# A change to a kernel

A Trainium2 kernel in raw Bass. Each change is traced through the code before it is run; then its result is given, and at the end why.

## The inputs

From the reference program:

~~~python
kernel_name = 'mk_recurrent_d2_jaxref_r8_50f9f7'
~~~

The reference program's inputs, by name, type and shape:

~~~text
L0_attn_x: float32 [8, 256, 256]
L0_attn_W_qkv: float32 [256, 768]
L0_attn_W_o: float32 [256, 256]
L0_ffn_W1: float32 [1024, 256]
L0_ffn_W2: float32 [256, 1024]
L0_ffn_W3: float32 [1024, 256]
L1_attn_wq: float32 [2048, 256]
L1_attn_wk: float32 [2048, 256]
L1_attn_wv: float32 [2048, 256]
L1_attn_wo: float32 [256, 2048]
L1_attn_q_norm_w: float32 [128]
L1_attn_k_norm_w: float32 [128]
L1_attn_rope_cos: float32 [256, 64]
L1_attn_rope_sin: float32 [256, 64]
L1_ffn_gate_w: float32 [16, 256]
L1_ffn_gate_b: float32 [16]
L1_ffn_w1_shared: float32 [256, 176]
L1_ffn_w2_shared: float32 [176, 256]
L1_ffn_w3_shared: float32 [256, 176]
L1_ffn_w1_routed: float32 [16, 256, 176]
L1_ffn_w2_routed: float32 [16, 176, 256]
L1_ffn_w3_routed: float32 [16, 256, 176]
~~~

## The kernel

This version passes the check below. Parts that the changes do not touch are left out, as marked.

~~~python
import concourse.bass as bass
from concourse import mybir
from contextlib import ExitStack
import math
F32 = mybir.dt.float32
F32R = mybir.dt.float32r
I32 = mybir.dt.int32
BF16 = mybir.dt.bfloat16
ALU = mybir.AluOpType
ACT = mybir.ActivationFunctionType
AX = mybir.AxisListType
P = 128
NB, T, D = 8, 256, 256
TT, KD = T // P, D // P
# ... lines 15 to 20 left out
NJ = FF // P
H1, E1 = 16, 128
# ... lines 23 to 30 stand in the diff
GROUP = 4
NG1 = (NTILE + GROUP - 1) // GROUP
# ... lines 33 to 38 stand in the diff
    ctx = ExitStack()
    with ctx:
        def sem(name):
            return ctx.enter_context(nc.semaphore(name))
        def sb(name, shape, dt=F32, stack=ctx):
            return stack.enter_context(nc.sbuf_tensor(name, shape, dt))
        banks = [ctx.enter_context(nc.psum_tensor(f"bank{i}", [P, 512], F32)) for i in range(2)]
        six = ctx.enter_context(nc.psum_tensor("six", [P, 6, 512], F32))
        trio, more = six[:, 0:3, :], six[:, 3:6, :]
        xs_all = sb("x_all", [P, NT, D])
# ... lines 49 to 59 left out
        def region(start, end):
            at = [start]
            def put(name, shape, dt=F32):
                size = math.prod(shape[1:]) * (2 if dt == BF16 else 4)
                t = nc.alloc_sbuf_tensor_at(name, shape, dt, offset=at[0])
                at[0] += (size + 31) // 32 * 32
                assert at[0] <= end, (name, at[0], end)
                return t
            return put
        LOW, XT_END, LATE, TOP = 52224, 52224 + 3 * 16384, 193536, 229344
        ATT_END = 32768
        raw = region(LOW - 16384, LOW)("raw", [P, 2, 2048])
        sa = region(LOW - 16384, LOW)
        had_h, had_l = sa("had_h", [P, NJ // 2, 2 * D], F32R), sa("had_l", [P, NJ // 2, 2 * D], F32R)
        sa = region(LOW, LATE)
        wqk_h, wqk_l = sa("wqk_h", [P, KD, 4 * P], F32R), sa("wqk_l", [P, KD, 4 * P], F32R)
        qkc = sa("qkc", [P, 4, T])
# ... lines 77 to 82 stand in the diff
        w2_a = sa("w2_a", [P, NJ * D])
# ... lines 84 to 88 left out
        xn0 = sa("xn0", [P, 2, TT, D])
# ... lines 90 to 92 left out
        zeros = sa("zeros", [P, 2 * D])
        sa = region(XT_END + ATT_END, LATE)
# ... lines 95 to 113 left out
        gate_bias, before = sa("gate_bias", [P, NE]), sa("before", [P, NE, NE])
# ... lines 115 to 126 left out
        sc = region(LOW, XT_END)
        xT1h, xT1l = sc("xT1h", [P, KD, NB * T], F32R), sc("xT1l", [P, KD, NB * T], F32R)
        g1 = sc("g1", [P, NT, D])
        own_h, own_l = (part[:, :, (NB - 1) * T:NB * T] for part in (xT1h, xT1l))
# ... lines 131 to 144 stand in the diff
        bw = ((bw0_h, bw0_l), (bw1_h, bw1_l))
# ... lines 146 to 155 left out
        sbb = region(LATE + 4 * 4096, TOP)
        yg = sbb("yg", [P, 2, TOPK, D])
# ... lines 158 to 168 stand in the diff
        consts_made, pow_made = sem("consts_made"), sem("pow_made")
        wa_hi, wa_lo = sem("wa_hi"), sem("wa_lo")
        fw_step, fw_lo, fw_done, w2_hi, w2_lo = (sem(n) for n in (
            "fw_step", "fw_lo", "fw_done", "w2_hi", "w2_lo"))
        xT0_ps, qk0_ps, v0_ps, s0_ps, nmaxT_ps, sT0_ps, y0_ps, yT0_ps, o0_ps, up_ps, down_ps = (sem(n) for n in (
            "xT0_ps", "qk0_ps", "v0_ps", "s0_ps", "nmaxT_ps", "sT0_ps", "y0_ps", "yT0_ps", "o0_ps", "up_ps",
            "down_ps"))
        yt0_sb, yq0_ps = sem("yt0_sb"), sem("yq0_ps")
        xT1_ps, lgT_ps, lg_ps, pos_ps = (sem(n) for n in ("xT1_ps", "lgT_ps", "lg_ps", "pos_ps"))
        xT0h_sb, qk_sb, qB_sb, v0_sb, exp0, yT0h_sb, th0_sb, hidh_sb = (sem(n) for n in (
            "xT0h_sb", "qk_sb", "qB_sb", "v0_sb", "exp0", "yT0h_sb", "th0_sb", "hidh_sb"))
        qk_spread = [sem("qk_spread0"), sem("qk_spread1")]
        thf_sb, xT1h_sb, lgT_sb, rth_sb = (sem(n) for n in ("thf_sb", "xT1h_sb", "lgT_sb", "rth_sb"))
        xT1_stored = sem("xT1_stored")
        xT1_loaded = [sem(f"xT1_loaded{b}") for b in range(NB - 1)]
        st0_sb, mv0_sb, ve0_sb, rs0_sb, xn0_sb = (sem(n) for n in ("st0_sb", "mv0_sb", "ve0_sb", "rs0_sb", "xn0_sb"))
        st1_sb, mv1_sb, ve1_sb, rs1_sb, xn1_sb = (sem(n) for n in ("st1_sb", "mv1_sb", "ve1_sb", "rs1_sb", "xn1_sb"))
        xT0l_sb, xT1l_sb, max0, z0_sb, hid_sb, hidl_sb = (sem(n) for n in (
            "xT0l_sb", "xT1l_sb", "max0", "z0_sb", "hid_sb", "hidl_sb"))
        rden0_sb, y0_sb, yT0l_sb, gf_sb, sgf_sb, x1_sb, route, slot_sb = (sem(n) for n in (
            "rden0_sb", "y0_sb", "yT0l_sb", "gf_sb", "sgf_sb", "x1_sb", "route", "slot_sb"))
        cells_cleared, slots_sb = sem("cells_cleared"), sem("slots_sb")
        cells_sent = [sem("cells_sent_even"), sem("cells_sent_odd")]
        qk1_ps, v1_ps, qT1_ps, kT1_ps, s1_ps, y1_ps, yT1_ps, o1_ps = (sem(n) for n in (
            "qk1_ps", "v1_ps", "qT1_ps", "kT1_ps", "s1_ps", "y1_ps", "yT1_ps", "o1_ps"))
        xs_sb, sq_sb, v1_sb, qT1_sb, tanh1, exp1, yT1h_sb, bw_hi = (sem(n) for n in (
            "xs_sb", "sq_sb", "v1_sb", "qT1_sb", "tanh1", "exp1", "yT1h_sb", "bw_hi"))
# ... lines 196 to 205 stand in the diff
        xT_sb, h2_sb, u2_sb, th2_sb, z2_sb, zT_sb, y2_sb = (sem(n) for n in (
            "xT_sb", "h2_sb", "u2_sb", "th2_sb", "z2_sb", "zT_sb", "y2_sb"))
# ... lines 208 to 221 stand in the diff
            eng.wait_ge(s, value)
        A_LOADS = 1
        def raw_ready(eng, n):
            eng.wait_ge(raw_loaded[n % 2], 16 * (n // 2 + 1))
# ... lines 226 to 235 left out
        hadamard, stairs32 = y0[:, 0, 0:P], y0[:, 1, :].rearrange("p (s k) -> p s k", s=2)
        block = ctx.enter_context(nc.Block())
        @block.sync
        def _(sp):
            sp.dma_start(xs_all[:, 0:TT, :], x[0].rearrange("(t p) d -> p t d", p=P)).then_inc(x0_loaded, 16)
            sp.dma_start(ident[:], ident_c).then_inc(ident_loaded, 16)
            sp.dma_start(q_row[:], q_row_c).then_inc(ident_loaded, 16)
            sp.dma_start(wqk_full[:].rearrange("p k c -> p (k c)"), pack_qk).then_inc(qk_loaded, 16)
            sp.dma_start(wvo_full[:], pack_vo).then_inc(vo_loaded, 16)
# ... lines 245 to 247 left out
                      .then_inc(ffn_loaded[n], 16)
# ... lines 249 to 256 stand in the diff
                for h in range(GH):
# ... lines 258 to 261 left out
            sp.wait_ge(consts_loaded, 16 * N_CONST)
# ... lines 263 to 275 left out
            def clear_cells(b):
                sp.wait_ge(pow_made, 5)
                after(sp, cells_cleared, 16 * b)
                sp.dma_start(rows_dram.rearrange("(e c p q) d -> c p e (q d)", e=NE + 1, c=NB, p=P)[b],
                             zeros[:].unsqueeze(1).to_broadcast([P, NE + 1, 2 * D])).then_inc(cells_cleared, 16)
            clear_cells(0)
            sp.wait_ge(fw_lo, 1)
            sp.dma_start(xs_all[:, NT // 2:NT, :],
# ... lines 284 to 291 stand in the diff
                sp.wait_ge(xT1l_sb, b + 1)
                for s, part in enumerate((xT1h_c, xT1l_c)):
                    sp.dma_start(xT1_dram[s, b],
                                 part[:].bitcast(F32).rearrange("p k t -> p (k t)")).then_inc(xT1_stored, 16)
# ... lines 296 to 306 stand in the diff
            sp.wait_ge(up_ps, NJ * last)
            for part in qk_spread:
                sp.wait_ge(part, 16 * GH * NB)
            sp.wait_ge(xT1_stored, 32 * (last - 1))
            for b in range(last - 1):
                load_norm(b, 0)
# ... lines 313 to 338 stand in the diff
                return nc.values_load_multi_w_load_instructions(
# ... lines 340 to 347 stand in the diff
                load_rows(j, j, c[j])
            for g in range(1, NG1 + 2):
                first = max(0, GROUP * (g - 2))
                c = cells(first, min(NTILE, GROUP * (g + 1)) - first)
# ... lines 352 to 359 stand in the diff
                    sp.wait_ge(bw_hi, 4 * (2 * w + n + 1))
                    sp.wait_ge(bw_lo, 4 * (2 * w + n + 1))
                    half = (A_LOADS + n) % 2
                    sp.dma_start(raw[:, half, :], pack_attn[bass.ds(2 * w + n + 2, 1)].rearrange("a p n -> p (a n)"))\
                      .then_inc(raw_loaded[half], 16)
# ... lines 365 to 370 left out
        def _(pe):
# ... lines 372 to 676 left out
            pe.wait_ge(ident_loaded, 32)
# ... lines 678 to 693 left out
            def shared_up(m):
# ... lines 695 to 698 left out
                w = [v[:].rearrange("p (k c) -> p k c", k=KD) for v in (sh_h, sh_l)]
# ... lines 700 to 704 left out
            def rows_T(i, j):
                pe.wait_ge(xg_loaded[j], 16 * (i // GROUP + 1))
                after(pe, xTl_sb, i - 1)
                for k in range(KD):
                    last = pe.transpose(six[:, j % 2, k * P:(k + 1) * P], xg[:, j, k * P:(k + 1) * P], ident[:])
                last.then_inc(xg_ps, 1)
# ... lines 711 to 722 stand in the diff
            def hidden_T(m, r):
                pe.wait_ge(z2_sb, m + 1)
                after(pe, zT_sb, m - 1)
# ... lines 726 to 741 stand in the diff
                    logits_T(t, six[:, 1, :], (own_h, own_l))
# ... lines 743 to 750 left out
                    tables_T(six[:, 0, :])
# ... lines 752 to 758 stand in the diff
                    hidden_T(m - 1, (m - 1) % 2)
            pe.wait_ge(tables_made, 1)
            expert_of = experts_of_tiles(mybir.EngineType.PE)
            pe.wait_ge(rth_sb, NB)
# ... lines 763 to 775 stand in the diff
            hidden_T(m - 1, (m - 1) % 2)
            expert_down(m - 1, (m - 1) % 2, expert_of(NTILE - 1))
# ... lines 778 to 858 left out
            def unit_pair(w, first):
                for i in range(2 * NB):
# ... lines 861 to 863 left out
                    after(pe, v1_sb, n)
# ... lines 865 to 871 stand in the diff
                            pe.wait_ge(yT1l_sb, n - 2)
# ... lines 873 to 876 left out
                    if not first or i >= 2:
                        mix1(n - 2, i - 2)
                    pe.wait_ge(xs_sb, 2 * n + 2)
                    if not first or i >= 3:
                        project_o(n - 3, i - 3)
                    if not first or i >= 1:
# ... lines 883 to 905 left out
        def _(act):
            def qk_hi(n):
                act.wait_ge(qk_loaded, 16)
                act.activation(qk_half(wqk_h, n), qk_half(wqk_full, n), ACT.Copy).then_inc(wa_hi, 1)
            def vo_hi():
                act.wait_ge(vo_loaded, 16)
                act.activation(wvo_h[:], wvo_full[:], ACT.Copy).then_inc(wa_hi, 1)
            def norm_T0(b):
                act.wait_ge(xT0_ps, b + 1)
                act.activation(xT0h[b % 2][:].rearrange("p k t -> p (k t)"), norm_bank(b), ACT.Copy).then_inc(xT0h_sb, 1)
# ... lines 916 to 927 left out
            def heads_T(b, g):
                act.wait_ge(y0_ps, 4 * b + g + 1)
                after(act, yq0_ps, 4 * b + g - 1)
                act.activation(yt0[:, g % 2, :], six[:, 4, 0:T], ACT.Copy).then_inc(yt0_sb, 1)
            def out_T(b):
                act.wait_ge(yT0_ps, b + 1)
                act.activation(yT0h[:].rearrange("p k t -> p (k t)"), banks[0][:, :], ACT.Copy).then_inc(yT0h_sb, 1)
# ... lines 935 to 939 left out
            def hidden_hi(b, j):
                act.wait_ge(hid_sb, 8 * b + j + 1)
                after(act, down_ps, 8 * b + j - 3)
                act.activation(hid_h[:, j % 4, :], hid[:, j % 2, :], ACT.Copy).then_inc(hidh_sb, 1)
# ... lines 944 to 947 left out
            def norm_T1(b, bank):
# ... lines 949 to 951 left out
                act.activation(xT1h_c[:].rearrange("p k t -> p (k t)"), bank, ACT.Copy).then_inc(xT1h_sb, 1)
            def norm_T1_last(b, bank):
                act.wait_ge(xT1_ps, b + 1)
                act.activation(own_h, bank.rearrange("p (k t) -> p k t", k=KD), ACT.Copy).then_inc(xT1h_sb, 1)
            def logits_T(b, bank):
                act.wait_ge(lgT_ps, b + 1)
                act.activation(lgT[:], bank[:, 0:T], ACT.Copy).then_inc(lgT_sb, 1)
# ... lines 959 to 962 left out
            def ffn_hi(w, full, n):
                act.wait_ge(ffn_loaded[n], 32)
                act.activation(ffn_half(w, n), ffn_half(full, n), ACT.Copy).then_inc(wa_hi, 1)
            def hadamard_hi():
                act.wait_ge(fw_step, 2)
                act.activation(had_h[:].rearrange("p j d -> p (j d)"),
                               xs_all[:, NT // 2:NT, :].rearrange("p t d -> p (t d)"), ACT.Copy).then_inc(w2_hi, 1)
            def down_hi(i):
                act.wait_ge(fw_done, i + 1)
                act.activation(w2_h[:, 2 * i:2 * i + 2, :].rearrange("p j d -> p (j d)"), HAD_BANK[i],
                               ACT.Copy, scale=0.25 * float(FF) ** -0.5).then_inc(w2_hi, 1)
            def values(b, par, bank=banks[1][:, :]):
                act.wait_ge(v0_ps, b + 1)
# ... lines 976 to 981 stand in the diff
                hidden_hi(0, 0)
# ... lines 983 to 991 left out
                down_hi(0)
# ... lines 993 to 1012 left out
            def batch(b, par, final):
# ... lines 1014 to 1018 left out
# ... lines 1019 to 1027 stand in the diff
                hidden_hi(b, 0)
# ... lines 1029 to 1072 left out
            def shared_tanh(m):
# ... lines 1074 to 1076 left out
                act.activation(th2[:, r, :], o[:, 0:HE], ACT.Tanh, scale=0.5).then_inc(th2_sb, 1)
            def shared_hidden_T(m, r):
                act.wait_ge(z2_ps, m + 1)
                after(act, down2_ps, m - 1)
                act.activation(zT[:, r, :, :].rearrange("p c t -> p (c t)"), six[:, 2 + r, 0:2 * P], ACT.Copy)\
                   .then_inc(zT_sb, 1)
            def expert_linear(m, r):
                act.wait_ge(up2_ps, m + 1)
                act.wait_ge(z2_sb, m - 1)
                act.activation(h2[:, r, :], banks[r][:, HE:2 * HE], ACT.Copy).then_inc(h2_sb, 1)
            def expert_tanh(m, r):
                act.wait_ge(u2_sb, m + 1)
                act.activation(th2[:, r, :], banks[r][:, 0:HE], ACT.Tanh, scale=0.5).then_inc(th2_sb, 1)
            def rows_T(i, r):
                act.wait_ge(xg_ps, i + 1)
                after(act, up2_ps, NS + i - 1)
                act.activation(xTh[:, r, :, :].rearrange("p k t -> p (k t)"), six[:, r, 0:KD * P], ACT.Copy).then_inc(xT_sb, 1)
# ... lines 1094 to 1102 stand in the diff
                    act.wait_ge(raw_loaded[raw_half], (v - par) * 8 + 16 * ((A_LOADS + par) // 2 + 1))
                    after(act, o1_ps, NB * (v - 1))
                c = slice(512 * q, 512 * q + 512)
                act.activation(bw[par][0][:, c], raw[:, raw_half, c], ACT.Copy).then_inc(bw_hi, 1)
            for m in range(NS):
                if m == 3:
                    logits_T(t, six[:, 1, :])
                if m == NS - 2:
                    act.wait_ge(tables_made, 1)
                    expert_of = experts_of_tiles(mybir.EngineType.Activation)
# ... lines 1113 to 1117 left out
                if m >= 2:
# ... lines 1119 to 1125 stand in the diff
            rows_T(0, 0)
            rows_T(1, 1)
            for i in range(NTILE):
                m = NS + i
                expert_linear(m, m % 2)
                if i < NTILE - 2:
                    up_parts(i + 2, i % 2)
                    rows_T(i + 2, i % 2)
# ... lines 1134 to 1141 stand in the diff
                act.wait_ge(rstd_sb, n + 1)
# ... lines 1143 to 1153 left out
            def step(n, i, first, last_unit, next_unit, final):
                def live(lag):
                    return not first or i >= lag
                for tt in range(TT):
# ... lines 1158 to 1160 left out
                    act.activation(xs[:, i % 2, tt, :, :, :].rearrange("p s h e -> p (s h e)"), banks[tt][:, :],
                                   ACT.Copy).then_inc(xs_sb, 1)
                act.wait_ge(v1_ps, n + 1)
                if first and i == 0:
                    act.wait_ge(pow_made, N_POW + 7)
                act.activation(v1[:, i % 4, :, :, 0:E1], banks[0][:, :].rearrange("p (t h e) -> p t h e", t=TT, h=2),
                               ACT.Copy).then_inc(v1_sb, 1)
# ... lines 1168 to 1209 left out
        def _(dve):
# ... lines 1211 to 1216 left out
            def lo(out, full, hi):
                return dve.tensor_tensor(out=out, in0=full, in1=f32(hi), op=ALU.subtract)
# ... lines 1219 to 1311 left out
            def router(b, part, bank=banks[1]):
# ... lines 1313 to 1354 left out
                if part == 6:
# ... lines 1356 to 1358 left out
                    dve.tensor_copy(slots_all[:, bass.ds(TT * b, TT), :], r_slot4[:]).then_inc(slots_sb, 1)
            def qk_lo(n):
                dve.wait_ge(wa_hi, n + 1)
                lo(qk_half(wqk_l, n), qk_half(wqk_full, n), qk_half(wqk_h, n)).then_inc(wa_lo, 1)
            def vo_lo():
                dve.wait_ge(wa_hi, 3)
                lo(wvo_l[:], wvo_full[:], wvo_h[:]).then_inc(wa_lo, 1)
            def ffn_lo(count, wl, full, wh, n):
                dve.wait_ge(wa_hi, count)
                lo(ffn_half(wl, n), ffn_half(full, n), ffn_half(wh, n)).then_inc(wa_lo, 1)
            def hadamard_lo():
                dve.wait_ge(w2_hi, 1)
                lo(had_l[:].rearrange("p j d -> p (j d)"), xs_all[:, NT // 2:NT, :].rearrange("p t d -> p (t d)"),
                   had_h[:].rearrange("p j d -> p (j d)")).then_inc(fw_lo, 1)
            def down_lo(i):
                dve.wait_ge(w2_hi, i + 2)
                c = slice(2 * i, 2 * i + 2)
                dve.scalar_tensor_tensor(out=w2_l[:, c, :].rearrange("p j d -> p (j d)"), in0=HAD_BANK[i],
                                         scalar=0.25 * float(FF) ** -0.5,
# ... lines 1378 to 1384 stand in the diff
                dve.wait_ge(x_loaded, 16 * N_X)
                dve.tensor_tensor(out=strict_b[:], in0=tri_mul[:], in1=ident[:], op=ALU.subtract)
# ... lines 1387 to 1425 left out
            def batch(b, final):
# ... lines 1427 to 1455 left out
                    stats(b + 2, st0, mv0, ve0, st0_sb, mv0_sb, ve0_sb)
# ... lines 1457 to 1464 stand in the diff
                heads_out(b, 2)
# ... lines 1466 to 1492 left out
            dve.wait_ge(consts_loaded, 16 * N_CONST)
# ... lines 1494 to 1498 left out
            dve.wait_ge(later_loaded, 16 * N_LATER)
# ... lines 1500 to 1503 left out
            def unit_lo(v, par, q):
# ... lines 1505 to 1507 left out
                lo(bw[par][1][:, c], raw[:, half, c], bw[par][0][:, c]).then_inc(bw_lo, 1)
# ... lines 1509 to 1532 left out
            def tables_row(bank):
                dve.wait_ge(tile_rows, 1)
                dve.tensor_copy(tile_row[0:1, :], bank[0:1, 0:NG1 * GROUP + NG1 * GROUP // PACK]).then_inc(tables_made, 1)
            def shared_hidden(m):
                r = m % 2
                dve.wait_ge(th2_sb, m + 1)
                dve.scalar_tensor_tensor(out=u2[:, r, :], in0=th2[:, r, :], scalar=1.0, in1=banks[r][:, 0:HE],
                                         op0=ALU.add, op1=ALU.mult).then_inc(u2_sb, 1)
            def shared_product(m):
# ... lines 1542 to 1544 left out
                dve.tensor_tensor(out=z2[:, r, 0:HE], in0=u2[:, r, :], in1=banks[r][:, HE:2 * HE], op=ALU.mult)\
                   .then_inc(z2_sb, 1)
# ... lines 1547 to 1561 stand in the diff
            def expert_silu(m, r):
                dve.wait_ge(th2_sb, m + 1)
                dve.wait_ge(u2_sb, m + 1)
                dve.wait_ge(z2_ps, m - 1)
                dve.scalar_tensor_tensor(out=z2[:, r, 0:HE], in0=th2[:, r, :], scalar=1.0, in1=banks[r][:, 0:HE],
                                         op0=ALU.add, op1=ALU.mult).then_inc(z2_sb, 1)
            dve.memset(z2[:, :, HE:2 * P], 0.0)
            for m in range(NS):
# ... lines 1570 to 1598 left out
            rows_lo(1, 1)
# ... lines 1600 to 1616 stand in the diff
                dve.tensor_tensor(out=sq[:, tt, :], in0=x_qk, in1=x_qk, op=ALU.mult).then_inc(sq_sb, 1)
# ... lines 1618 to 1624 left out
            def key_T(n, i, unit):
                dve.wait_ge(kT1_ps, n + 1)
                dve.tensor_tensor(out=kT1[:, i % 2, :, :], in0=more[:, 2, :].rearrange("p (h t) -> p h t", h=2),
                                  in1=qk_scale[:, bass.ds(2 * unit, 2)].unsqueeze(2).to_broadcast([P, 2, T]),
# ... lines 1629 to 1696 left out
            dve.wait_ge(pow_made, N_POW + 6)
# ... lines 1698 to 1715 left out
        def _(pool):
# ... lines 1717 to 1724 left out
            pool.wait_ge(pow_made, 4)
# ... lines 1726 to 1732 stand in the diff
            def residual(b):
                pool.wait_ge(sgf_sb, b + 1)
                xb = xs_all[:, bass.ds(2 * b, TT), :]
                pool.tensor_tensor(out=xb, in0=gate0[:], in1=xb, op=ALU.add).then_inc(x1_sb, 1)
            def hidden_lo(b, j):
# ... lines 1738 to 1743 stand in the diff
                for n in range(first, first + count):
                    tt, k = n // TOPK, n % TOPK
                    pool.indirect_dma_start(
                        out=rows_dram,
                        out_offset=bass.IndirectOffsetOnAxis(ap=slots_all[:, TT * b + tt, k:k + 1], axis=0),
                        in_=(xn1_even, xn1_odd)[b % 2][:, tt, :], in_offset=None, bounds_check=CELLS * P - 1,
                        oob_is_err=False).then_inc(cells_sent[b % 2], 16)
            def batch(b, first, final):
# ... lines 1752 to 1758 stand in the diff
                hidden_lo(b, 2)
                if first:
# ... lines 1761 to 1777 left out
            pool.wait_ge(later_loaded, 16 * N_LATER)
# ... lines 1779 to 1781 left out
            pool.wait_ge(pow_made, N_POW + 2)
            pool.tensor_tensor(out=cosT_sb[:], in0=cosT_sb[:], in1=sinT_sb[:], op=ALU.add).then_inc(pow_made, 1)
            pool.wait_ge(pow_made, N_POW + 3)
            pool.tensor_tensor(out=cosT_sb[:], in0=cosT_sb[:], in1=col[0], op=ALU.mult).then_inc(pow_made, 1)
            pool.wait_ge(pow_made, N_POW + 4)
            pool.tensor_tensor(out=cosT_sb[:], in0=cosT_sb[:], in1=col[1], op=ALU.mult).then_inc(pow_made, 1)
            pool.wait_ge(pow_made, N_POW + 5)
            pool.tensor_scalar(out=qk_scale[:], in0=cosT_sb[:], scalar1=float(E1) ** -0.5 / CAP, scalar2=0.0,
                               op0=ALU.mult, op1=ALU.add).then_inc(pow_made, 1)
            pool.wait_ge(pow_made, N_POW + 6)
# ... lines 1792 to 1817 left out
            def unit_pair(w, first):
                for i in range(2 * NB):
# ... lines 1820 to 1823 left out
                    if n == 0:
                        for j in range(GROUP):
                            pool.wait_ge(y2_stored[j], 16 * ((NTILE - 1 - j) // GROUP + 1))
                    if n < 2 * NT:
                        fetch_rows(n)
            def fetch_rows(u):
                v = u // 2
                after(pool, g1_sb, TOPK * (v - 1))
                for k in range(u % 2 * 2, u % 2 * 2 + 2):
                    pool.indirect_dma_start(
                        out=yg[:, v % 2, k, :], out_offset=None, in_=rows_dram,
# ... lines 1835 to 1843 stand in the diff
                up_parts(i, i % 2)
            pool.wait_ge(down2_ps, NS + NTILE)
# ... lines 1846 to 1850 left out
def _layouts(x, W_qkv, W_o, W1, W2, W3, wq, wk, wv, wo, gate_w, w1s, w2s, w3s, w1r, w2r, w3r):
# ... lines 1852 to 1871 left out
    return dict(pack_qk=qk, pack_vo=np.concatenate(vo, 1),
                pack_w1=chunks(np.ascontiguousarray(W1.T)).reshape(P, -1),
                pack_w3=chunks(np.ascontiguousarray(W3.T)).reshape(P, -1),
                pack_w2=chunks(np.ascontiguousarray(W2.T)).reshape(P, -1),
                pack_attn=np.stack(attn), pack_shared=expert(w1s, w3s, w2s),
                pack_experts=np.stack([expert(w1r[e], w3r[e], w2r[e]) for e in range(NE)]))
# ... lines 1878 to 1880 left out
def _constants():
# ... lines 1882 to 1884 left out
    hadamard = np.array([[1.0]])
    while hadamard.shape[0] < P:
        hadamard = np.block([[hadamard, hadamard], [hadamard, -hadamard]])
# ... lines 1888 to 1897 left out
    before = np.broadcast_to((np.arange(NE)[None, :] < np.arange(NE)[:, None]), (P, NE, NE))
# ... lines 1899 to 1925 left out
~~~

## The check

Each version is built for the chip and then run in the instruction-level simulator with its race detector on. The run must end, and the outputs must be finite and agree with the reference within bounds. A version can fail by a data race, a semaphore race, a deadlock, NaN or inf, wrong values, a read of memory that it has not written, or a refusal by the build. The simulator fills memory that was never written with NaN and refuses most reads of bytes that still belong to an earlier tile.

## Change 1, to the kernel above

~~~diff
--- before.py
+++ after.py
@@ -23,8 +23,8 @@
 NU = H1 // 2
 CAP = 50.0
 NE, TOPK, HE = 16, 4, 176
-UW = KD * 2 * HE
-EW = UW + 2 * D
+UW, DW = KD * 2 * HE, 2 * D
+EW = UW + DW
 NS = NT
 CELLS = (NE + 1) * NT
 NTILE = TOPK * NT + NE - 1
@@ -33,6 +33,7 @@
 PACK = 4
 ROUTE = 18
 UNIT0 = NTILE - 7
+STAGED = (4, 4, 4, 4)
 LN_EPS, RMS_EPS = 1e-5, 1e-6
 def build(nc, x, pack_qk, pack_vo, pack_w1, pack_w3, pack_w2, pack_attn, pack_experts, pack_shared, gate_b, q_norm, k_norm,
           rope_cosT, rope_sinT, ident_c, hadamard_c, stairs_c, tri_mul_c, q_row_c, k_rows_c, before_c, route_c, out):
@@ -77,6 +78,9 @@
         xT0h_even, xT0l_even = sa("xT0h_even", [P, KD, T], F32R), sa("xT0l_even", [P, KD, T], F32R)
         w1_h, w1_l = sa("w1_h", [P, KD, FF], F32R), sa("w1_l", [P, KD, FF], F32R)
         w3_h, w3_l = sa("w3_h", [P, KD, FF], F32R), sa("w3_l", [P, KD, FF], F32R)
+        stage_full = region(XT_END, LATE)("stage_full", [P, 4, DW])
+        stage_l = region(XT_END, LATE)("stage_l", [P, 4, DW], F32R)
+        stage_h = region(LOW - 4 * DW * 4, LOW)("stage_h", [P, 4, DW], F32R)
         wqk_full = region(LOW + 4096, LATE)("wqk_full", [P, KD, 4 * P])
         w1_full, w3_full = (region(LOW + at, LATE)(name, [P, KD, FF]) for name, at in (
             ("w1_full", 3 * 8192), ("w3_full", 5 * 8192)))
@@ -131,14 +135,19 @@
         sc = region(XT_END, LATE)
         sh_h, sh_l = sc("sh_h", [P, KD * 2 * HE], F32R), sc("sh_l", [P, KD * 2 * HE], F32R)
         up_h = region(XT_END, LATE)("up_h", [P, 2, UW], F32R)
-        experts = sc("experts", [P, NE, EW])
-        h2, u2, th2 = sc("h2", [P, 2, HE]), sc("u2", [P, 2, HE]), sc("th2", [P, 2, HE])
-        z2, zT = sc("z2", [P, 2, 2 * P]), sc("zT", [P, 2, 2, P])
+        ex_up, ex_dn = sc("ex_up", [P, NE, UW]), sc("ex_dn", [P, NE, DW], F32R)
+        th2, z2 = sc("th2", [P, 2, HE]), sc("z2", [P, 2, 2 * P])
+        zT = sc("zT", [P, 2, 2, P])
+        zTh = region(XT_END + 4 * (2 * UW + NE * EW + 2 * HE + 4 * P), LATE)("zTh", [P, 2, 2, P], F32R)
+        u2 = region(XT_END + 4 * (2 * UW + NE * EW + 2 * HE + 8 * P), LATE)("u2", [P, 2, HE])
+        h2, zTl_even = sc("h2", [P, 2, HE]), sc("zTl_even", [P, 2, P], F32R)
         sc = region(LATE, TOP)
         bw0_h, bw0_l = sc("bw0_h", [P, 2048], F32R), sc("bw0_l", [P, 2048], F32R)
         xg, y2 = sc("xg", [P, GROUP, D]), sc("y2", [P, GROUP, D])
         xTh, xTl = sc("xTh", [P, 2, KD, P], F32R), sc("xTl", [P, 2, KD, P], F32R)
         up_l = sc("up_l", [P, 2, UW], F32R)
+        zTl = (zTl_even, sc("zTl_odd", [P, 2, P], F32R))
+        dn_l = [region(LOW - 16384 + 4 * c, LOW)(f"dn_l{n}", [P, DW], F32R) for n, c in enumerate((0, EW, UW))]
         sbb = region(XT_END, LATE)
         s_acc = sbb("s_acc", [P, NT, D])
         bw1_h, bw1_l = sbb("bw1_h", [P, 2048], F32R), sbb("bw1_l", [P, 2048], F32R)
@@ -158,11 +167,12 @@
         th_g = sbb("th_g", [P, TT * D])
         cells_dram = nc.dram_tensor("cells_scratch", [CELLS, P, D], F32).ap()
         rows_dram = cells_dram.rearrange("c p d -> (c p) d")
+        dn_dram = nc.dram_tensor("dn_scratch", [2, NE, P, DW], F32).ap()
         xT1_dram = nc.dram_tensor("xT1_scratch", [2, NB, P, KD * T], F32).ap()
         x0_loaded, x_loaded, later_loaded, consts_loaded = (sem(n) for n in (
             "x0_loaded", "x_loaded", "later_loaded", "consts_loaded"))
-        ident_loaded, qk_loaded, vo_loaded, w2_loaded = (sem(n) for n in (
-            "ident_loaded", "qk_loaded", "vo_loaded", "w2_loaded"))
+        ident_loaded, qk_loaded, vo_loaded, stage_loaded = (sem(n) for n in (
+            "ident_loaded", "qk_loaded", "vo_loaded", "stage_loaded"))
         ffn_loaded = [sem("ffn_half0_loaded"), sem("ffn_half1_loaded")]
         raw_loaded = [sem("raw_loaded0"), sem("raw_loaded1")]
         out_stored = sem("out_stored")
@@ -196,10 +206,12 @@
         ssq_sb, msq_sb, rstd_sb, qn_sb, masked1 = (sem(n) for n in ("ssq_sb", "msq_sb", "rstd_sb", "qn_sb", "masked1"))
         kT1_sb, rden1_sb, y1_sb, yT1l_sb, acc1, bw_lo = (sem(n) for n in (
             "kT1_sb", "rden1_sb", "y1_sb", "yT1l_sb", "acc1", "bw_lo"))
-        sh_hi, sh_lo, tile_rows, tables_made, experts_loaded = (sem(n) for n in (
-            "sh_hi", "sh_lo", "tile_rows", "tables_made", "experts_loaded"))
+        ex_hi, ex_lo, tile_rows, tables_made, experts_loaded = (sem(n) for n in (
+            "ex_hi", "ex_lo", "tile_rows", "tables_made", "experts_loaded"))
         TABLE_STEPS = 12
-        xTl_sb, up_hi, up_lo, yr_sb = sem("xTl_sb"), sem("up_hi"), sem("up_lo"), sem("yr_sb")
+        xTl_sb, zTh_sb = sem("xTl_sb"), sem("zTh_sb")
+        dn_made, dn_stored = sem("dn_made"), sem("dn_stored")
+        dn_loaded = [sem(f"dn_loaded{n}") for n in range(3)]
         xg_loaded = [sem(f"xg_loaded{j}") for j in range(GROUP)]
         y2_stored = [sem(f"y2_stored{j}") for j in range(GROUP)]
         xg_ps, up2_ps, z2_ps, down2_ps = (sem(n) for n in ("xg_ps", "up2_ps", "z2_ps", "down2_ps"))
@@ -208,14 +220,18 @@
         yg_loaded = [sem(f"yg_loaded{n}") for n in range(4)]
         g1_sb, thg_sb, gate_sb, so_sb, o_sb_made = (sem(n) for n in (
             "g1_sb", "thg_sb", "gate_sb", "so_sb", "o_sb_made"))
-        N_CONST, N_W2, N_X, N_LATER, N_POW = 2, 2, 4, 6, 5
+        N_CONST, N_W2, N_X, N_LATER, N_POW, N_EXPERT = 2, 2, 4, 6, 5, 6
         def experts_of_tiles(engine):
             packed = nc.values_load_multi_w_load_instructions(
                 tile_pack[0:1, :], engines=[engine], min_val=0, max_val=NE ** PACK - 1,
                 skip_runtime_bounds_check_because="four numbers of experts, each under sixteen, as base-16 digits")[1]
             return lambda i: (packed[i // PACK] >> (4 * (i % PACK))) & (NE - 1)
-        def weights(e, first, count):
-            return experts[:, bass.ds(e, 1), first:first + count].rearrange("p a n -> p (a n)")
+        def weights(w, e, first, count):
+            return w[:, bass.ds(e, 1), first:first + count].rearrange("p a n -> p (a n)")
+        def staged(r):
+            return range(sum(STAGED[:r]), sum(STAGED[:r + 1]))
+        def parts_made(r):
+            return r + sum(STAGED[:r])
         def after(eng, s, value):
             if isinstance(value, int) and value <= 0:
                 return
@@ -249,8 +265,8 @@
             load_ffn(0)
             sp.dma_start(stairs32, stairs_c).then_inc(consts_loaded, 16)
             sp.dma_start(kA.rearrange("p g t -> p (g t)"), k_rows_c).then_inc(consts_loaded, 16)
-            sp.dma_start(hadamard[:], hadamard_c).then_inc(w2_loaded, 16)
-            sp.dma_start(w2_a[:], pack_w2).then_inc(w2_loaded, 16)
+            sp.dma_start(hadamard[:], hadamard_c).then_inc(stage_loaded, 16)
+            sp.dma_start(w2_a[:], pack_w2).then_inc(stage_loaded, 16)
             def spread(b, u):
                 sp.wait_ge(qk_sb, 2 * b + 2)
                 after(sp, sT0_ps, 4 * (b - 1) + 2 * u + 2)
@@ -284,8 +300,19 @@
                          x[NB // 2:NB].rearrange("b (t p) d -> p (b t) d", p=P)).then_inc(later_loaded, 16)
             sp.wait_ge(fw_done, 4)
             sp.dma_start(raw[:, 0, 0:EW], pack_shared).then_inc(raw_loaded[0], 16)
-            sp.dma_start(raw[:, 1, :], pack_attn[0]).then_inc(raw_loaded[1], 16)
+            def load_down(r):
+                e = staged(r)
+                sp.dma_start(stage_full[:], pack_experts[e[0]:e[-1] + 1, :, UW:EW].rearrange("e p n -> p e n"))\
+                  .then_inc(stage_loaded, 16)
+            def store_down(r):
+                e = staged(r)
+                sp.wait_ge(dn_made, parts_made(r + 1))
+                for s, part in enumerate((stage_h, stage_l)):
+                    sp.dma_start(dn_dram[s, e[0]:e[-1] + 1].rearrange("e p n -> p e n"),
+                                 part[:].bitcast(F32)).then_inc(dn_stored, 16)
+                sp.wait_ge(dn_stored, 32 * (r + 1))
             spread(1, 0)
+            load_down(0)
             clear_cells(1)
             spread(1, 1)
             def store_norm(b):
@@ -296,11 +323,20 @@
             def load_norm(b, s):
                 sp.dma_start((xT1h, xT1l)[s][:, :, b * T:(b + 1) * T].bitcast(F32),
                              xT1_dram[s, b].rearrange("p (k t) -> p k t", k=KD)).then_inc(xT1_loaded[b], 16)
-            def load_expert(e):
-                sp.dma_start(experts[:, e, :], pack_experts[e]).then_inc(experts_loaded, 16)
+            def load_experts(first, end):
+                sp.dma_start(ex_up[:, first:end, :], pack_experts[first:end, :, 0:UW].rearrange("e p n -> p e n"))\
+                  .then_inc(experts_loaded, 16)
+                sp.dma_start(ex_dn[:, first:end, :].bitcast(F32), dn_dram[0, first:end].rearrange("e p n -> p e n"))\
+                  .then_inc(experts_loaded, 16)
             last = NB - 1
             for b in range(1, last):
                 spread(b + 1, 0)
+                if b <= len(STAGED):
+                    store_down(b - 1)
+                if b < len(STAGED):
+                    load_down(b)
+                if b == len(STAGED):
+                    sp.dma_start(raw[:, 1, :], pack_attn[0]).then_inc(raw_loaded[1], 16)
                 store_norm(b - 1)
                 clear_cells(b + 1)
                 spread(b + 1, 1)
@@ -313,26 +349,23 @@
             store_norm(last - 1)
             sp.wait_ge(sT0_ps, NG * NB)
             sp.wait_ge(cells_cleared, 16 * NB)
-            for e in range(5):
-                load_expert(e)
+            load_experts(0, 5)
             sp.wait_ge(xT1_stored, 32 * last)
             load_norm(last - 1, 0)
             sp.wait_ge(y0_ps, NG * NB)
             sp.wait_ge(up_ps, NJ * NB)
             for b in range(last):
                 load_norm(b, 1)
-            for e in range(5, 10):
-                load_expert(e)
+            load_experts(5, 10)
             sp.wait_ge(yT0_ps, NB)
             sp.wait_ge(down_ps, NJ * NB)
-            for e in range(10, NE):
-                load_expert(e)
+            load_experts(10, NE)
             def load_rows(i, j, cell):
                 after(sp, xg_ps, i - GROUP + 1)
                 sp.dma_start(xg[:, j, :], cells_dram[bass.ds(cell, 1)].rearrange("a p d -> p (a d)"))\
                   .then_inc(xg_loaded[j], 16)
             def store_rows(i, j, cell):
-                sp.wait_ge(yr_sb, i + 1)
+                sp.wait_ge(y2_sb, NS + i + 1)
                 sp.dma_start(cells_dram[bass.ds(cell, 1)].rearrange("a p d -> p (a d)"), y2[:, j, :])\
                   .then_inc(y2_stored[j], 16)
             def cells(first, count):
@@ -340,8 +373,18 @@
                     tile_cell[0:1, first:first + count] if isinstance(first, int) else tile_cell[0:1, bass.ds(first, count)],
                     engines=[mybir.EngineType.SP], min_val=0, max_val=CELLS - 1,
                     skip_runtime_bounds_check_because="a tile lies in its expert's rows or in the spare ones")[1]
+            def load_down_l(i):
+                if i < 2:
+                    sp.wait_ge(ex_lo, 1)
+                else:
+                    sp.wait_ge(down2_ps, NS + i - 2)
+                sp.dma_start(dn_l[i % 3][:].bitcast(F32), dn_dram[1, bass.ds(expert_of(i), 1)].rearrange("a p n -> p (a n)"))\
+                  .then_inc(dn_loaded[i % 3], 16)
             sp.wait_ge(tables_made, 1)
+            expert_of = experts_of_tiles(mybir.EngineType.SP)
             c = cells(0, GROUP)
+            load_down_l(0)
+            load_down_l(1)
             for sent in cells_sent:
                 sp.wait_ge(sent, 16 * TT * TOPK * NB // 2)
             for j in range(GROUP):
@@ -352,8 +395,11 @@
                 for i in range(GROUP * g, GROUP * (g + 1)):
                     if i < NTILE:
                         load_rows(i, i % GROUP, c[i - first])
-                    if 0 <= i - 7 < NTILE:
-                        store_rows(i - 7, (i - 7) % GROUP, c[i - 7 - first])
+                    if 2 <= i - 5 < NTILE:
+                        load_down_l(i - 5)
+                    if 0 <= i - 8 < NTILE:
+                        store_rows(i - 8, (i - 8) % GROUP, c[i - 8 - first])
+            sp.wait_ge(down2_ps, NS + NTILE)
             sp.dma_start(raw[:, 0, :], pack_attn[1]).then_inc(raw_loaded[0], 16)
             with sp.Fori(0, NU // 2 - 1) as w:
                 for n in range(2):
@@ -711,12 +757,12 @@
             def expert_up(m, i, r):
                 pe.wait_ge(z2_sb, m - 1)
                 pe.wait_ge(xTl_sb, i + 1)
-                pe.wait_ge(up_hi, i + 1)
+                pe.wait_ge(ex_hi, i + 2)
                 o, c = banks[r][:, 0:2 * HE], [slice(k * 2 * HE, (k + 1) * 2 * HE) for k in range(KD)]
                 for k in range(KD):
                     pe.matmul(o, xTh[:, r, k, :], up_h[:, r, c[k]], start=k == 0, stop=False)
                     pe.matmul(o, xTl[:, r, k, :], up_h[:, r, c[k]], start=False, stop=False)
-                pe.wait_ge(up_lo, i + 1)
+                pe.wait_ge(ex_lo, i + 2)
                 for k in range(KD):
                     last = pe.matmul(o, xTh[:, r, k, :], up_l[:, r, c[k]], start=False, stop=k == KD - 1)
                 last.then_inc(up2_ps, 1)
@@ -726,16 +772,26 @@
                 for c in range(2):
                     last = pe.transpose(six[:, 2 + r, c * P:(c + 1) * P], z2[:, r, c * P:(c + 1) * P], ident[:])
                 last.then_inc(z2_ps, 1)
-            def expert_down(m, r, e=None):
+            def shared_down(m, r):
                 pe.wait_ge(zT_sb, m + 1)
-                after(pe, y2_sb, min(m - 1, NS))
-                after(pe, yr_sb, m - 1 - NS)
+                after(pe, y2_sb, m - 1)
                 for c in range(2):
-                    first = UW + c * D
-                    w = raw[:, 0, first:first + D] if e is None else weights(e, first, D)
-                    last = pe.matmul(six[:, 4 + r, 0:D], zT[:, r, c, :], w, start=c == 0, stop=c == 1)
+                    last = pe.matmul(six[:, 4 + r, 0:D], zT[:, r, c, :], raw[:, 0, UW + c * D:UW + (c + 1) * D],
+                                     start=c == 0, stop=c == 1)
                 last.then_inc(down2_ps, 1)
-            pe.wait_ge(sh_lo, 1)
+            def expert_down(m, r, e):
+                i = m - NS
+                pe.wait_ge(zT_sb, m + 1)
+                pe.wait_ge(y2_sb, m - 1)
+                pe.wait_ge(dn_loaded[i % 3], 16 * (i // 3 + 1))
+                o = six[:, 4 + r, 0:D]
+                for c in range(2):
+                    w = weights(ex_dn, e, c * D, D)
+                    pe.matmul(o, zTh[:, r, c, :], w, start=c == 0, stop=False)
+                    pe.matmul(o, zTl[r][:, c, :], w, start=False, stop=False)
+                    last = pe.matmul(o, zTh[:, r, c, :], dn_l[i % 3][:, c * D:(c + 1) * D], start=False, stop=c == 1)
+                last.then_inc(down2_ps, 1)
+            pe.wait_ge(ex_lo, 1)
             for m in range(NS):
                 if m == 3:
                     pe.wait_ge(slot_sb, NB)
@@ -752,7 +808,7 @@
                 if m == 3:
                     pe.wait_ge(gf_sb, NB)
                 if m >= 2:
-                    expert_down(m - 2, m % 2)
+                    shared_down(m - 2, m % 2)
                 if m == 2:
                     pe.wait_ge(sgf_sb, NB)
                 if m >= 1:
@@ -763,13 +819,16 @@
             rows_T(0, 0)
             rows_T(1, 1)
             pe.wait_ge(slot_sb, NB + 1)
-            pe.wait_ge(experts_loaded, 16 * NE)
+            pe.wait_ge(experts_loaded, 16 * N_EXPERT)
             for i in range(NTILE):
                 m = NS + i
                 expert_up(m, i, i % 2)
                 if i < NTILE - 2:
                     rows_T(i + 2, (i + 2) % GROUP)
-                expert_down(m - 2, m % 2, expert_of(i - 2) if i >= 2 else None)
+                if i < 2:
+                    shared_down(m - 2, m % 2)
+                else:
+                    expert_down(m - 2, m % 2, expert_of(i - 2))
                 hidden_T(m - 1, (m - 1) % 2)
             m = NS + NTILE
             expert_down(m - 2, m % 2, expert_of(NTILE - 2))
@@ -865,7 +924,7 @@
                     project_qk(n, i, 0)
                     after(pe, acc1, n - 3)
                     if first and i == 1:
-                        pe.wait_ge(yr_sb, NTILE)
+                        pe.wait_ge(y2_sb, NS + NTILE)
                     project_qk(n, i, 1)
                     if not first or i >= 1:
                         if not first or i >= 3:
@@ -976,6 +1035,9 @@
                 after(act, y0_ps, 4 * b)
                 act.activation(v0[:, par, :, :, 0:E0], bank.rearrange("p (t h e) -> p t h e", t=TT, h=H0),
                                ACT.Copy).then_inc(v0_sb, 1)
+            def down_hi(r):
+                act.wait_ge(stage_loaded, 16 * (N_W2 + r + 1))
+                act.activation(stage_h[:], stage_full[:], ACT.Copy).then_inc(dn_made, 1)
             def first_batch():
                 gate_tanh(0, 0)
                 gate_tanh(0, 1)
@@ -1019,9 +1081,12 @@
                 out_T(t)
                 exps(b, 0)
                 values(b, par)
+                if b <= len(STAGED):
+                    down_hi(b - 1)
                 if final:
                     raw_ready(act, 0)
-                    act.activation(sh_h[:], raw[:, 0, 0:KD * 2 * HE], ACT.Copy).then_inc(sh_hi, 1)
+                    act.wait_ge(dn_stored, 32 * len(STAGED))
+                    act.activation(sh_h[:], raw[:, 0, 0:KD * 2 * HE], ACT.Copy).then_inc(ex_hi, 1)
                 heads_T(b, 0)
                 gate_tanh(b, 0)
                 gate_tanh(b, 1)
@@ -1094,9 +1159,12 @@
             def rows_out(m, r, out):
                 act.wait_ge(down2_ps, m + 1)
                 act.activation(out, six[:, 4 + r, 0:D], ACT.Copy).then_inc(y2_sb, 1)
+            def expert_out(i, j):
+                after(act, y2_stored[j], 16 * (i // GROUP))
+                rows_out(NS + i, j % 2, y2[:, j, :])
             def up_parts(i, r):
                 after(act, up2_ps, NS + i - 1)
-                act.activation(up_h[:, r, :], weights(expert_of(i), 0, UW), ACT.Copy).then_inc(up_hi, 1)
+                act.activation(up_h[:, r, :], weights(ex_up, expert_of(i), 0, UW), ACT.Copy).then_inc(ex_hi, 1)
             def unit_hi(v, par, q):
                 raw_half = (A_LOADS + par) % 2
                 if q == 0:
@@ -1119,7 +1187,7 @@
                     rows_out(m - 2, m % 2, g1[:, m - 2, :])
                 if m >= 1:
                     shared_hidden_T(m - 1, (m - 1) % 2)
-            act.wait_ge(experts_loaded, 16 * NE)
+            act.wait_ge(experts_loaded, 16 * N_EXPERT)
             act.wait_ge(up2_ps, NS)
             up_parts(0, 0)
             up_parts(1, 1)
@@ -1134,8 +1202,12 @@
                 expert_tanh(m, m % 2)
                 if i < 2:
                     rows_out(m - 2, i, g1[:, m - 2, :])
+                else:
+                    expert_out(i - 2, (i - 2) % GROUP)
                 if 0 <= i - UNIT0 < 4:
                     unit_hi(0, 0, i - UNIT0)
+            for i in (NTILE - 2, NTILE - 1):
+                expert_out(i, i % GROUP)
             def scores_exp(n, i):
                 r = i % 2
                 act.wait_ge(s1_ps, n + 1)
@@ -1378,7 +1450,7 @@
                                          in1=f32(w2_h[:, c, :]).rearrange("p j d -> p (j d)"),
                                          op0=ALU.mult, op1=ALU.subtract).then_inc(w2_lo, 1)
             def hadamard_consts():
-                dve.wait_ge(w2_loaded, 16 * N_W2)
+                dve.wait_ge(stage_loaded, 16 * N_W2)
                 dve.tensor_copy(hadamard_r[:], hadamard[:])
                 dve.tensor_scalar(out=hadamard_n[:], in0=hadamard[:], scalar1=-1.0, scalar2=None, op0=ALU.mult)
             def router_consts():
@@ -1457,8 +1529,8 @@
                 norm_T1(t, banks[0][:, :])
                 hidden(b, 3)
                 if final:
-                    dve.wait_ge(sh_hi, 1)
-                    lo(sh_l[:], raw[:, 0, 0:KD * 2 * HE], sh_h[:]).then_inc(sh_lo, 1)
+                    dve.wait_ge(ex_hi, 1)
+                    lo(sh_l[:], raw[:, 0, 0:KD * 2 * HE], sh_h[:]).then_inc(ex_lo, 1)
                 maxima(b, 3)
                 queries_max(b, 3)
                 hidden(b, 4)
@@ -1547,15 +1619,17 @@
             def hidden_T(m, r):
                 dve.wait_ge(z2_ps, m + 1)
                 after(dve, down2_ps, m - 1)
-                dve.tensor_copy(zT[:, r, :, :].rearrange("p c t -> p (c t)"), six[:, 2 + r, 0:2 * P]).then_inc(zT_sb, 1)
+                if m < NS:
+                    dve.tensor_copy(zT[:, r, :, :].rearrange("p c t -> p (c t)"), six[:, 2 + r, 0:2 * P]).then_inc(zT_sb, 1)
+                else:
+                    zh = zTh[:, r, :, :].rearrange("p c t -> p (c t)")
+                    dve.tensor_copy(zh, six[:, 2 + r, 0:2 * P]).then_inc(zTh_sb, 1)
+                    dve.wait_ge(zTh_sb, m - NS + 1)
+                    lo(zTl[r][:].rearrange("p c t -> p (c t)"), six[:, 2 + r, 0:2 * P], zh).then_inc(zT_sb, 1)
             def rows_lo(i, r):
                 dve.wait_ge(xT_sb, i + 1)
                 lo(xTl[:, r, :, :].rearrange("p k t -> p (k t)"), six[:, r, 0:KD * P],
                    xTh[:, r, :, :].rearrange("p k t -> p (k t)")).then_inc(xTl_sb, 1)
-            def expert_out(i, j):
-                dve.wait_ge(down2_ps, NS + i + 1)
-                after(dve, y2_stored[j], 16 * (i // GROUP))
-                dve.tensor_copy(y2[:, j, :], six[:, 4 + i % 2, 0:D]).then_inc(yr_sb, 1)
             def expert_hidden(m, r):
                 dve.wait_ge(h2_sb, m - NS + 1)
                 dve.tensor_tensor(out=banks[r][:, 0:HE], in0=banks[r][:, 0:HE], in1=h2[:, r, :], op=ALU.mult).then_inc(u2_sb, 1)
@@ -1600,17 +1674,13 @@
             for i in range(NTILE):
                 m = NS + i
                 expert_hidden(m, m % 2)
-                if i >= 2:
-                    expert_out(i - 2, (i - 2) % GROUP)
                 hidden_T(m - 1, (m - 1) % 2)
+                expert_silu(m, m % 2)
                 if i < NTILE - 2:
                     rows_lo(i + 2, i % 2)
-                expert_silu(m, m % 2)
                 if 0 <= i - UNIT0 < 4:
                     unit_lo(0, 0, i - UNIT0)
             hidden_T(NS + NTILE - 1, (NS + NTILE - 1) % 2)
-            for i in (NTILE - 2, NTILE - 1):
-                expert_out(i, i % GROUP)
             def squares(n, i, tt):
                 dve.wait_ge(xs_sb, 2 * n + tt + 1)
                 x_qk = xs[:, i % 2, tt, :, :, :].rearrange("p s h e -> p (s h e)")
@@ -1726,7 +1796,7 @@
             inverse_root(0, ve0, rs0, ve0_sb, rs0_sb)
             w2_b = xs_all[:, NT // 2:NT, :].rearrange("p t d -> p (t d)")
             pairs_in, pairs_out = (v.rearrange("p (g two c) -> p g two c", two=2, c=D) for v in (w2_a[:], w2_b))
-            pool.wait_ge(w2_loaded, 16 * N_W2)
+            pool.wait_ge(stage_loaded, 16 * N_W2)
             for n, op in enumerate((ALU.add, ALU.subtract)):
                 pool.tensor_tensor(out=pairs_out[:, :, n, :], in0=pairs_in[:, :, 0, :], in1=pairs_in[:, :, 1, :], op=op)\
                     .then_inc(fw_step, 1)
@@ -1738,6 +1808,12 @@
                 pool.wait_ge(hidh_sb, 8 * b + j + 1)
                 pool.tensor_tensor(out=hid_l[:, j % 4, :], in0=hid[:, j % 2, :], in1=hid_h[:, j % 4, :].bitcast(F32),
                                    op=ALU.subtract).then_inc(hidl_sb, 1)
+            def down_lo(r, parts):
+                if r < len(STAGED):
+                    pool.wait_ge(dn_made, parts_made(r) + 1)
+                    for n in parts:
+                        pool.tensor_tensor(out=stage_l[:, n, :], in0=stage_full[:, n, :],
+                                           in1=stage_h[:, n, :].bitcast(F32), op=ALU.subtract).then_inc(dn_made, 1)
             def send_rows(b, first, count):
                 pool.wait_ge(cells_cleared, 16 * b + 16)
                 pool.wait_ge(slots_sb, b + 1)
@@ -1752,7 +1828,10 @@
                 t = b - 1
                 if not first:
                     residual(t)
+                    down_lo(b - 1, (0, 1))
                 hidden_lo(b, 0)
+                if not first:
+                    down_lo(b - 1, (2, 3))
                 hidden_lo(b, 1)
                 if not first:
                     inverse_root(t, ve1, rs1, ve1_sb, rs1_sb)
@@ -1835,9 +1914,9 @@
                         in_offset=bass.IndirectOffsetOnAxis(ap=slots_all[:, v, k:k + 1], axis=0),
                         bounds_check=CELLS * P - 1, oob_is_err=False).then_inc(yg_loaded[u % 4], 16)
             def up_parts(i, r):
-                pool.wait_ge(up_hi, i + 1)
-                pool.tensor_tensor(out=up_l[:, r, :], in0=weights(expert_of(i), 0, UW), in1=up_h[:, r, :].bitcast(F32),
-                                   op=ALU.subtract).then_inc(up_lo, 1)
+                pool.wait_ge(ex_hi, i + 2)
+                pool.tensor_tensor(out=up_l[:, r, :], in0=weights(ex_up, expert_of(i), 0, UW), in1=up_h[:, r, :].bitcast(F32),
+                                   op=ALU.subtract).then_inc(ex_lo, 1)
             pool.wait_ge(tables_made, 1)
             expert_of = experts_of_tiles(mybir.EngineType.Pool)
             for i in range(NTILE):
~~~

### Trace

1. The diff, hunk by hunk.
- Constants: DW=512, UW=704, EW=1216; STAGED is four fours.
- SBUF: `stage_full` and `stage_l` share XT_END; `stage_h` is the last 8192 bytes below LOW. `experts` splits into `ex_up` and `ex_dn`. `zTh`, `u2`, `h2`, `zTl`, `dn_l` are placed.
- DRAM: `dn_dram`. Semaphores: `stage_loaded`, `ex_hi`, `ex_lo`, `zTh_sb`, `dn_made`, `dn_stored`, `dn_loaded`; `yr_sb` goes.
- SP: `load_down`, `store_down`, `load_experts`, `load_down_l`; stores lag by 8; pack_attn[0] and [1] load later.
- PE: `shared_down`, and a three-term `expert_down`.
- ACT: `down_hi`, `expert_out`. DVE: split `hidden_T`, reordered loop. Pool: `down_lo`.

2. Addresses. LOW=52224, XT_END=101376, LATE=193536. `sh_h`, `sh_l` end at 107008. `ex_up` takes 16*2816=45056, to 152064. `ex_dn` takes 16*2048=32768, to 184832. `th2` ends at 186240, `z2` at 188288, `zT` at 190336, `h2` at 191744, `zTl_even` at 192768, under LATE. `zTh` is at 101376+4*21728=188288, exactly `zT`. `u2` is at 101376+88960=190336, exactly `h2`. From LATE: 16384+4096+4096+4096+5632+1024=35328, under 35808. Everything fits.

3. Does `h2` overwrite a live `u2`? `expert_linear(16)` writes slot 0 after `z2_sb` 15, so product 14 has read `u2` slot 0. `expert_linear(17)` waits for 16, which covers slot 1. Closed by `act.wait_ge(z2_sb, m - 1)`.

4. Does `zTh` overwrite a live `zT`? `hidden_T(16)` waits for `down2_ps` 15, after shared_down(14) on slot 0. The same wait covers `zTl`. The low half waits for `zTh_sb` m-NS+1 before reading `zh`, which the same-engine read needs. PE reuses six[2+r] only after `zT_sb`, which follows the second PSUM read. The operands are one PSUM and one SBUF input, legal on VectorE.

5. Staging. In the printed layout `wqk` to `w3_l` ends at XT_END, so `w2_a` holds 101376..109568 and `stage_full` reuses it. `load_down(0)` follows `fw_done` 4, after Pool has read `w2_a`. `down_hi(0)` waits for stage_loaded 48. For r=0, `dn_made` is 1 from ACT, then 5 from Pool; `store_down(0)` waits for 5. For r=1, Pool waits for 6 and SP for 10; for r=3, SP waits for 20. SP waits for `dn_stored` 32*(r+1) before the next load, so the two incrementers are ordered. `stage_l` over `stage_full` is the same element at the same address, one part per Pool instruction. Before `sh_h` lands there, ACT waits for `dn_stored` 128. Lines 84 to 88 and 90 to 92, which could place other names there, are left out.

6. Can `store_down` deadlock SP? In batch b it needs ACT's `down_hi(b-1)` after `values`, and Pool past hidden_lo(b,0). Neither printed part needs spread(b+1,1) or clear_cells(b+1). No cycle is visible.

7. `dn_l` starts at floats 0, 1216 and 704 of raw half 0. Slot 0 covers the shared up weights, free after `ex_lo` 1. Slot 2 is the shared down weights; tile 2 waits for down2_ps 16, after shared_down(15). Tile 3 waits for 17, so tile 0 is finished. Half 1 receives pack_attn[0] only after `store_down(3)`; half 0 receives pack_attn[1] after `down2_ps` NS+NTILE. These close.

8. Tile loop on SP. NTILE=79, NG1=20, g reaches 21, i reaches 87. The last store is i-8=78 at i=86; the last `load_down_l` is 78 at i=83. In the last group first=76, so c indices 0..2 exist. At i=7, load_rows(7) needs rows_T(3) and load_down_l(2) needs shared_down(15), both in PE trip 1. In a middle trip, expert_out(40) needs store 36, at SP i=44, which needs rows_T(40) from PE trip 38 and y2_sb for tile 36. No cycle. `y2_sb` is now incremented by ACT only, in order.

9. `load_experts(0, 5)`. Old code: experts 0..4 filled 107008..131328 after `sT0_ps` NG*NB and `cells_cleared`. Experts 5..9 filled 131328..155648 after `y0_ps` and `up_ps`. Experts 10..15 filled 155648..184832 after `yT0_ps` and `down_ps`. Address order followed the order in which memory came free.

10. New code: ex_up[0:5] fills 107008..121088, inside the old first span. ex_dn[0:5] starts at 152064 and fills 152064..162304, behind only `sT0_ps` and `cells_cleared`. Of that, 152064..155648 used to wait for `y0_ps` and `up_ps`, and 155648..162304 for `yT0_ps` NB and `down_ps` NJ*NB. ex_dn[5:10] fills 162304..172544 after `y0_ps` and `up_ps`, where the old write also waited for `yT0_ps` and `down_ps`.

11. Is anything live there? `sa = region(XT_END + ATT_END, LATE)` starts at 134144, so both new spans lie in this second region. Its allocations, among lines 95 to 113, are left out, so no owner can be named. No wait in `load_experts` orders its DMA against last-batch y0, yT0, up or down matmuls. The old second pair of waits had no printed purpose but the loads of experts 10..15, which implies something in 155648..184832 is read until then. The region starting beyond the part freed by the score transposes points the same way.

12. Could a later wait protect it? A DMA is ordered after another engine's access only by what its issuer waited for. The `y0_ps`, `up_ps`, `yT0_ps` and `down_ps` waits come after these DMAs are issued, so they do not help. Matmuls, or engine reads and writes of last-batch tensors, would be unordered with the DMA write.

13. Remaining places: `experts_loaded` 16*6 matches three calls of two DMAs. `ex_hi`/`ex_lo` offsets of i+2 match one shared increment plus i+1. These close.

14. Weighing. Staging, down slots and tile loop are consistent. The one access without a closing line is the early `ex_dn` write, which drops the waits those addresses had. It would be met in the last attention batch, ahead of expert work. The forecast is a data race there; the hidden allocations leave room for a pass if those bytes are idle.

Verdict before the run: it fails with a data race (chance of passing: 30 in 100).

### Result

The version deadlocked.

~~~text
DeadlockException: Deadlock detected!
simulate(): machine quiescent with 71 timeline(s) still parked — deadlock:
  core 0 I-15425: parked on SemWait { wait: SyncWait { sync_type: semaphore, id: 107, ant_name: Some("stage_loaded"), wait_mode: sem_ge_imm, wait_value: Some(48), wait_reg: None }, receive_overhead_ns: 8 }
  core 0 I-19567: parked on SemWait { wait: SyncWait { sync_type: semaphore, id: 120, ant_name: Some("w2_hi"), wait_mode: sem_ge_imm, wait_value: Some(2), wait_reg: None }, receive_overhead_ns: 7 }
[cut]
~~~

## Trying a fix

The wait for `stage_loaded` 48 is 16 * (2 + 0 + 1), from the new ACT `down_hi(0)`. The wait for `w2_hi` 2 is DVE's `down_lo(0)`. The message is cut after these two. ACT's function already had `def down_hi(i)`, which scales `HAD_BANK[i]` into `w2_h` and increments `w2_hi`. The change's `def down_hi(r)` rebinds that name before `first_batch()` runs, so its `down_hi(0)` waits for staging. SP issues that third stage load only after `fw_done` 4 and `spread(1, 0)`, whose `qk_sb` 4 likely belongs to batch 1, beyond the parked ACT. `hadamard_hi` supplies only `w2_hi` 1. Both functions must exist: renaming the staging one and its printed call spares left-out calls. Pool's `down_lo` and DVE's are in separate functions, so they do not clash.

~~~diff
--- before.py
+++ after.py
@@ -1036,5 +1036,5 @@
                 act.activation(v0[:, par, :, :, 0:E0], bank.rearrange("p (t h e) -> p t h e", t=TT, h=H0),
                                ACT.Copy).then_inc(v0_sb, 1)
-            def down_hi(r):
+            def stage_hi(r):
                 act.wait_ge(stage_loaded, 16 * (N_W2 + r + 1))
                 act.activation(stage_h[:], stage_full[:], ACT.Copy).then_inc(dn_made, 1)
@@ -1083,5 +1083,5 @@
                 values(b, par)
                 if b <= len(STAGED):
-                    down_hi(b - 1)
+                    stage_hi(b - 1)
                 if final:
                     raw_ready(act, 0)
~~~

The first batch again converts W2 and raises `w2_hi`, while batches 1 to 4 call the staging copy under its own name. No count or address changes. The run now reaches code that the deadlock hid: the early `ex_dn` load of step 10 drops waits its bytes once had, and may race with the last attention batch. The left-out allocations decide that, so the odds are about even. Chance of passing: 50 in 100.

The patched version failed with a data race.

~~~text
RaceCondition: Single-core race (core 0)
WRITE(ex_dn_147) without proper synchronization with prior op READ(w2_h_89) which is PE instruction #3582, but this WRITE is only synchronized with PE instructions through #3565. The current op is SDMA packets on HWDGE queue of SP (qSPDynamicHW) engines 0,1,2,3,4,5,6,7,8,9,10,11,12,13,14,15 (#130 on engine 0).
Prior Instruction I-6883 :  PE Matmult out=[dt.float32@six_set+2816:[[3072, 128], [1, 256]]] in=[dt.float32r@w2_h_89_set+768:[[2048, 128], [1, 256]], dt.float32r@hid_l_97_set+896:[[1024, 128], [1, 128]]] start_tensor_calc=False stop_tensor_calc=False tile_size=(128, 128) tile_position=(0, 0) 
[cut]
~~~

### A second try, on top of the first

The rename cured the deadlock; a race that it hid now shows, the one forecast in steps 10 and 12. The write is SP's DMA into `ex_dn`; the earlier read is a PE matmul of `w2_h` with `hid_l`, a down projection. PE instruction #3582 is that read, and SP's waits reach only #3565. The message is cut after the first instruction. `ex_dn` spans 152064 to 184832. Old experts 10 to 15 spanned 155648 to 184832, behind `yT0_ps` NB and `down_ps` NJ*NB; the change issues `ex_dn[0:5]` and `ex_dn[5:10]` before those waits. All of `ex_dn` must follow them. The `ex_up` parts end at 121088, 135168 and 152064, each behind waits that covered those bytes before. One `ex_dn` DMA makes four loads, so `N_EXPERT` becomes 4.

~~~diff
--- before.py
+++ after.py
@@ -221,5 +221,5 @@
         g1_sb, thg_sb, gate_sb, so_sb, o_sb_made = (sem(n) for n in (
             "g1_sb", "thg_sb", "gate_sb", "so_sb", "o_sb_made"))
-        N_CONST, N_W2, N_X, N_LATER, N_POW, N_EXPERT = 2, 2, 4, 6, 5, 6
+        N_CONST, N_W2, N_X, N_LATER, N_POW, N_EXPERT = 2, 2, 4, 6, 5, 4
         def experts_of_tiles(engine):
             packed = nc.values_load_multi_w_load_instructions(
@@ -327,6 +327,4 @@
                 sp.dma_start(ex_up[:, first:end, :], pack_experts[first:end, :, 0:UW].rearrange("e p n -> p e n"))\
                   .then_inc(experts_loaded, 16)
-                sp.dma_start(ex_dn[:, first:end, :].bitcast(F32), dn_dram[0, first:end].rearrange("e p n -> p e n"))\
-                  .then_inc(experts_loaded, 16)
             last = NB - 1
             for b in range(1, last):
@@ -361,4 +359,5 @@
             sp.wait_ge(down_ps, NJ * NB)
             load_experts(10, NE)
+            sp.dma_start(ex_dn[:].bitcast(F32), dn_dram[0].rearrange("e p n -> p e n")).then_inc(experts_loaded, 16)
             def load_rows(i, j, cell):
                 after(sp, xg_ps, i - GROUP + 1)
~~~

Every `ex_dn` byte is now written after `y0_ps`, `up_ps`, `yT0_ps` and `down_ps`, the waits the old loads of those addresses had, so the `w2_h` read is ordered. Three `ex_up` loads and one `ex_dn` load give 64 on `experts_loaded`, matching both waiters. No space changes. The remaining risk is the tile loop, not yet reached: moved `z2`, `zTh` and the `dn_l` slots, whose printed waits close. Chance of passing: 73 in 100.

The patched version passed the check.

The run confirms the rename and the later `ex_dn` load together; it was not on a chip. The patch cures both faults, but gives up the overlap of the early `ex_dn` loads with the last attention batch. "All of `ex_dn` must follow them" is too strong, and "the waits the old loads of those addresses had" holds only from 155648 on: the old loads of 152064 to 155648 waited only for `y0_ps` and `up_ps`. No run tested `ex_dn[5:10]` alone. The lines that place `w2_h` and those that raise `down_ps` are left out, so that the restored `down_ps` wait is the one that orders this read is inferred from the old order of the loads and from the pass.

## Why change 1 failed

Python keeps one binding per name in a scope and looks it up when the call runs, as the two definitions in ACT's function show. Before the change there was one printed `down_hi`, so `first_batch` reached the `w2_h` copy. A chip would hang too: the Trainium skill's page on debugging hangs lists unsatisfiable semaphore waits as a cause.

The second fault has its own rule: a DMA is ordered after another engine's access only through the waits that its issuer has passed, directly or through a chain of waits. Before the change, address order followed wait order, so `down_ps` at `NJ * NB` stood ahead of every load that reached 155648 or beyond.

The trace in hindsight. Step 5 is where the deadlock was missed. "`down_hi(0)` waits for stage_loaded 48" is true of the new body, but the step took that body for the batch calls only and never asked which other calls use that name. The older `def down_hi(i)`, the `down_hi(0)` inside `first_batch` and DVE's `dve.wait_ge(w2_hi, i + 2)` are all printed. Listing the printed writers of `w2_hi` that can still run leaves only `hadamard_hi`.

Step 6 then tested `store_down` for a cycle and missed that the first batch never gets past the new wait, so "No cycle is visible" does not clear the kernel as a whole. Step 14's "Staging, down slots and tile loop are consistent" is false for staging, and the early `ex_dn` write, the one access that it left open, was not the only fault.

The race of steps 10 to 12 was real, but the deadlock came first. The second run named the owner that step 11 could not, `w2_h`. Step 12 is too broad in placing all four waits after "these DMAs": `ex_dn[5:10]` is issued after the `y0_ps` and `up_ps` waits, as step 10 says, and lacks only those for `yT0_ps` and `down_ps`.

To carry over. When a change adds a helper, search its scope for any other definition and for every call of that name, then recount every semaphore the older body incremented. When it splits a buffer, recheck each new address range against the waits that its bytes had before.
